# Piece-major DRAM layout for x, load waits of the first projections, and a reordered schedule on the Pool, Scalar, Vector and Tensor engines

A Trainium2 kernel in raw Bass, reviewed for correctness before it was run.

## The reference

~~~python
import numpy as np
import jax
import jax.numpy as jnp
def _softmax(x, axis=-1):
    return jax.nn.softmax(x, axis=axis)
def _gelu(x):
    return jax.nn.gelu(x, approximate=True)
def _silu(x):
    return jax.nn.silu(x)
def _sigmoid(x):
    return jax.nn.sigmoid(x)
def _layernorm(x, axis=-1, eps=1e-05):
    m = jnp.mean(x, axis=axis, keepdims=True)
    v = jnp.var(x, axis=axis, keepdims=True)
    return (x - m) / jnp.sqrt(v + eps)
def _scatter_add(tgt, idx, src, axis=0):
    return tgt.at[idx].add(src)
def _segment_sum(src, seg, n):
    return jax.ops.segment_sum(src, seg, n)
kernel_name = 'mk_conv_seq_d1_conv_nchw512_r4_563306'
def setup_inputs(seed: int=0):
    np.random.seed(seed)
    _w = jnp.asarray
    def _rec_inputs():
        import jax
        import jax.numpy as jnp
        _gk = jax.random.key(seed)
        x = -0.000125 + 0.9999 * jax.random.normal(jax.random.fold_in(_gk, 1), (16, 128, 16, 16), jnp.float32)
        return x
    x = _rec_inputs()
    def _L0_conv_setup():
        import jax, jax.numpy as jnp
        import numpy as np
        B, C, H, W, HEADS = (16, 128, 16, 16, 8)
        EPS = 1e-05
        key = jax.random.key(seed)
        ks = jax.random.split(key, 5)
        s = C ** (-0.5)
        return {'x': jax.random.normal(ks[0], (B, C, H, W), dtype=jnp.float32), 'Wq': jax.random.normal(ks[1], (C, C), dtype=jnp.float32) * s, 'Wk': jax.random.normal(ks[2], (C, C), dtype=jnp.float32) * s, 'Wv': jax.random.normal(ks[3], (C, C), dtype=jnp.float32) * s, 'Wo': jax.random.normal(ks[4], (C, C), dtype=jnp.float32) * s, 'gamma': jnp.ones((C,), dtype=jnp.float32), 'beta': jnp.zeros((C,), dtype=jnp.float32)}
    _L0_conv_all = _L0_conv_setup()
    _L0_conv_in = {k: v for k, v in _L0_conv_all.items() if k in ('Wq', 'Wk', 'Wv', 'Wo', 'gamma', 'beta')}
    del _L0_conv_all
    return {'x': x, 'L0_conv_Wq': _L0_conv_in['Wq'], 'L0_conv_Wk': _L0_conv_in['Wk'], 'L0_conv_Wv': _L0_conv_in['Wv'], 'L0_conv_Wo': _L0_conv_in['Wo'], 'L0_conv_gamma': _L0_conv_in['gamma'], 'L0_conv_beta': _L0_conv_in['beta']}
def reference(x, L0_conv_Wq, L0_conv_Wk, L0_conv_Wv, L0_conv_Wo, L0_conv_gamma, L0_conv_beta):
    import jax
    import jax.numpy as jnp
    def _L0_conv_ref(x, Wq, Wk, Wv, Wo, gamma, beta):
        import jax, jax.numpy as jnp
        import numpy as np
        B, C, H, W, HEADS = (16, 128, 16, 16, 8)
        EPS = 1e-05
        Bb, Cc, Hh, Ww = x.shape
        d = Cc // HEADS
        n = Hh * Ww
        def proj(Wt):
            return jnp.einsum('oc,bchw->bohw', Wt, x).reshape(Bb, HEADS, d, n)
        q = proj(Wq)
        k = proj(Wk)
        v = proj(Wv)
        k = jax.nn.softmax(k, axis=-2)
        context = jnp.einsum('bhdn,bhen->bhde', k, v)
        out = jnp.einsum('bhdn,bhde->bhen', q, context)
        out = out.reshape(Bb, Cc, Hh, Ww)
        out = jnp.einsum('oc,bchw->bohw', Wo, out)
        y = out + x
        mean = jnp.mean(y, axis=(0, 2, 3), keepdims=True)
        var = jnp.var(y, axis=(0, 2, 3), keepdims=True)
        yn = (y - mean) * jax.lax.rsqrt(var + EPS)
        return yn * gamma[None, :, None, None] + beta[None, :, None, None]
    def _gn(v, G=32, eps=1e-05):
        B_, C_, H_, W_ = v.shape
        g = v.reshape(B_, G, C_ // G, H_, W_)
        m = jnp.mean(g, axis=(2, 3, 4), keepdims=True)
        s = jnp.var(g, axis=(2, 3, 4), keepdims=True)
        return ((g - m) / jnp.sqrt(s + eps)).reshape(v.shape)
    def _ln_c(v, eps=1e-06):
        m = jnp.mean(v, axis=1, keepdims=True)
        s = jnp.var(v, axis=1, keepdims=True)
        return (v - m) / jnp.sqrt(s + eps)
    def _ln_t(v, eps=1e-05):
        m = jnp.mean(v, axis=-1, keepdims=True)
        s = jnp.var(v, axis=-1, keepdims=True)
        return (v - m) / jnp.sqrt(s + eps)
    def _to_tokens(v):
        B_, C_, H_, W_ = v.shape
        return v.reshape(B_, C_, H_ * W_).transpose(0, 2, 1)
    def _from_tokens(t, like):
        B_, C_, H_, W_ = like.shape
        return t.transpose(0, 2, 1).reshape(B_, C_, H_, W_)
    x = _L0_conv_ref(x, L0_conv_Wq, L0_conv_Wk, L0_conv_Wv, L0_conv_Wo, L0_conv_gamma, L0_conv_beta)
    return x
_drawn_inputs = setup_inputs
def setup_inputs(seed=0):
    import zlib
    import numpy as np
    out = dict(_drawn_inputs(seed))
    spreads = {'L0_conv_gamma': (1.0, 0.2), 'L0_conv_beta': (0.0, 0.1)}
    factors = {}
    for name, (base, spread) in spreads.items():
        noise = np.random.default_rng([zlib.crc32(name.encode()), seed]).standard_normal(out[name].shape)
        drawn = base * np.exp(spread * noise) if base else spread * noise
        out[name] = jnp.asarray(drawn.astype(out[name].dtype))
    for name, factor in factors.items():
        out[name] = (out[name] * factor).astype(out[name].dtype)
    return out
~~~

## The kernel before

This version passed the check below.

~~~python
from contextlib import ExitStack
import concourse.bass as bass
from concourse import mybir
ALU = mybir.AluOpType
ACT = mybir.ActivationFunctionType
AX = mybir.AxisListType
F32 = mybir.dt.float32
F32R = mybir.dt.float32r
B = 16
C = 128
N = 256
HEADS = 8
D = C // HEADS
CH = N // 128
T = 32
TILES = C // T
PAIRS = B // 2
PN = 2 * N
EPS = 1e-5
WHOLE = 4
LOW_BY_VECTOR = (4, 6)
IN_PSUM = 10
WARM_UP = 6
KV_BANK = [0, 1, 2, 3, 4, 5, 0, 1, 2, 3, 0, 1, 2, 3, 0, 1]
Y_BANK = {10: 4, 11: 4, 12: 2, 13: 2, 14: 3, 15: 0}
STORES = [
    (0, 1, [("vector", 0, 1)]),
    (4, 6, [("vector", 4, 6)]),
    (1, 2, [("vector", 1, 2)]),
    (8, 12, [("vector", 8, 10), ("scalar", 10, 12)]),
    (2, 4, [("vector", 2, 4)]),
    (12, 16, [("vector", 12, 14), ("vector", 14, 15), ("vector", 15, 16)]),
    (6, 8, [("scalar", 6, 8)]),
]
def attention_batchnorm(nc: bass.Bass, x, w, affine, out):
    with ExitStack() as ctx:
        def sb(name, shape, dt=F32):
            return ctx.enter_context(nc.sbuf_tensor(name, shape, dt))
        def ps(name, shape, dt=F32):
            return ctx.enter_context(nc.psum_tensor(name, shape, dt))
        def sem(name):
            return ctx.enter_context(nc.semaphore(name))
        w_sb = sb("w_sb", [C, 5 * C])
        wkv = w_sb[:, 0:2 * C]
        wq = w_sb[:, 2 * C:3 * C]
        wo = [w_sb[:, 3 * C:4 * C], w_sb[:, 4 * C:5 * C]]
        wkv_hi = sb("wkv_hi", [C, 2 * C], F32R)
        wkv_lo = sb("wkv_lo", [C, 2 * C], F32R)
        same_head = sb("same_head", [C, C])
        two_tiles = sb("two_tiles", [C, 2 * T])
        head_mask = sb("head_mask", [C, T])
        gamma_beta = sb("gamma_beta", [C, 2])
        x_sb = sb("x_sb", [C, B, N])
        y_sb = sb("y_sb", [C, B, N])
        x_hi = sb("x_hi", [C, B, N], F32R)
        x_lo = sb("x_lo", [C, B, N], F32R)
        k_max = sb("k_max", [128, B, CH * HEADS])
        probs = sb("probs", [128, B, CH, C])
        k_sum = sb("k_sum", [128, B, CH * HEADS])
        k_inv = sb("k_inv", [128, B, CH * HEADS])
        v_sb = sb("v_sb", [128, B, CH, C])
        ct_sb = sb("ct_sb", [C, B, T])
        u_sb = sb("u_sb", [C, B, C])
        a_hi = sb("a_hi", [C, B, C], F32R)
        a_lo = sb("a_lo", [C, B, C], F32R)
        stats = sb("stats", [C, (PAIRS + 1) * 6])
        mean_var = sb("mean_var", [C, 2])
        eps = sb("eps", [C, 1])
        std = sb("std", [C, 1])
        rstd = sb("rstd", [C, 1])
        mean_gamma = sb("mean_gamma", [C, 1])
        scale = sb("scale", [C, 1])
        shift = sb("shift", [C, 1])
        banks = ps("banks", [128, 8, 512])
        def kv_ps(lo, hi):
            return banks[:, KV_BANK[lo]:KV_BANK[lo] + hi - lo, :].rearrange("n b (g c) -> n b g c", g=CH)
        def own_bank(p):
            return 7 - p % 2 * 2
        def ct_ps(p):
            return banks[:, own_bank(p), 0:2 * T].rearrange("e (b d) -> e b d", b=2)
        def u_ps(p):
            first = min(own_bank(p), 6)
            return banks[:, first:first + 2, 128:256]
        def a_ps(p):
            return banks[:, own_bank(p), 256:512]
        def y_ps(lo, hi):
            bank = Y_BANK.get(lo, 4)
            first = (lo % 2) * N if bank == Y_BANK.get(lo ^ 1, 4) else 0
            return banks[:, bank, first:first + (hi - lo) * N].rearrange("c (b n) -> c b n", n=N)
        def y_source(lo, hi):
            return y_sb[:, lo:hi, :] if hi <= IN_PSUM else y_ps(lo, hi)
        wkv_landed = sem("wkv_landed")
        wqo_landed = sem("wqo_landed")
        affine_landed = sem("affine_landed")
        x_landed = [sem(f"x_landed{i}") for i in range(8)]
        mask_step = sem("mask_step")
        consts_ready = sem("consts_ready")
        w_hi_ready = sem("w_hi_ready")
        w_lo_ready = sem("w_lo_ready")
        x_hi_ready = sem("x_hi_ready")
        x_lo_ready = sem("x_lo_ready")
        x_lo_by_vector = sem("x_lo_by_vector")
        first_hi_ready = sem("first_hi_ready")
        first_lo_ready = sem("first_lo_ready")
        kv_ready = sem("kv_ready")
        max_ready = sem("max_ready")
        shift_ready = sem("shift_ready")
        exp_ready = sem("exp_ready")
        sum_ready = sem("sum_ready")
        inv_ready = sem("inv_ready")
        probs_ready = sem("probs_ready")
        v_ready = sem("v_ready")
        ct_ready = sem("ct_ready")
        ct_masked = sem("ct_masked")
        u_ready = sem("u_ready")
        u_copied = sem("u_copied")
        a_ready = sem("a_ready")
        a_hi_ready = sem("a_hi_ready")
        a_lo_ready = sem("a_lo_ready")
        y_ready = sem("y_ready")
        y_copied = sem("y_copied")
        x_placed = sem("x_placed")
        x_added = sem("x_added")
        y_counted = sem("y_counted")
        aggregated = sem("aggregated")
        rstd_ready = sem("rstd_ready")
        mean_gamma_ready = sem("mean_gamma_ready")
        affine_ready = sem("affine_ready")
        std_ready = sem("std_ready")
        out_by_vector = sem("out_by_vector")
        out_by_scalar = sem("out_by_scalar")
        stored = sem("stored")
        PIECES = [(0, 1), (1, 2), (2, 4), (4, 6), (6, 8), (8, 10), (10, 12), (12, 16)]
        block = ctx.enter_context(nc.Block())
        @block.sync
        def _(sp):
            for i, (lo, hi) in enumerate(PIECES):
                sp.dma_start(x_sb[:, lo:hi, :], x[:, lo:hi, :]).then_inc(x_landed[i], 16)
                if i == 5:
                    sp.dma_start(w_sb[:, 2 * C:5 * C], w[:, 2 * C:5 * C]).then_inc(wqo_landed, 16)
            sp.dma_start(gamma_beta[:, :], affine).then_inc(affine_landed, 16)
            vector_steps = scalar_steps = 0
            for lo, hi, made_by in STORES:
                for engine, _, _ in made_by:
                    if engine == "vector":
                        vector_steps += 1
                        sp.wait_ge(out_by_vector, vector_steps)
                    else:
                        scalar_steps += 1
                        sp.wait_ge(out_by_scalar, scalar_steps)
                sp.dma_start(out[:, lo:hi, :], y_sb[:, lo:hi, :]).then_inc(stored, 16)
            sp.wait_ge(stored, 16 * len(STORES))
        @block.gpsimd
        def _(pool):
            nc.gpsimd.memset(same_head[:, :], 1.0).then_inc(mask_step, 1)
            pool.wait_ge(mask_step, 1)
            blocks = same_head[:, :].rearrange("p (h d) -> p h d", d=D)
            nc.gpsimd.affine_select(out=blocks, in_=blocks, compare_op=ALU.is_ge, fill=0.0, base=0,
                                    pattern=[[-D, HEADS], [0, D]], channel_multiplier=1).then_inc(mask_step, 1)
            pool.wait_ge(mask_step, 2)
            nc.gpsimd.affine_select(out=blocks, in_=blocks, compare_op=ALU.is_ge, fill=0.0, base=D - 1,
                                    pattern=[[D, HEADS], [0, D]], channel_multiplier=-1).then_inc(mask_step, 1)
            pool.wait_ge(mask_step, 3)
            nc.gpsimd.tensor_tensor(two_tiles[:, :], same_head[:, 0:2 * T], same_head[:, 2 * T:4 * T],
                                    ALU.add).then_inc(mask_step, 1)
            pool.wait_ge(mask_step, 4)
            nc.gpsimd.tensor_tensor(head_mask[:, :], two_tiles[:, 0:T], two_tiles[:, T:2 * T],
                                    ALU.add).then_inc(consts_ready, 1)
            def split_lo(lo, hi):
                if lo < WHOLE:
                    pool.wait_ge(first_hi_ready, hi)
                else:
                    pool.wait_ge(x_hi_ready, hi - WHOLE)
                nc.gpsimd.tensor_tensor(x_lo[:, lo:hi, :], x_sb[:, lo:hi, :], x_hi[:, lo:hi, :].bitcast(F32),
                                        ALU.subtract).then_inc(first_lo_ready if lo < WHOLE else x_lo_ready, hi - lo)
            def normalise(lo, hi):
                pool.wait_ge(inv_ready, hi)
                inv = k_inv[:, lo:hi, :].rearrange("n b (h o) -> n (b h) o", o=1)
                heads = probs[:, lo:hi].rearrange("n b g (h d) -> n (b g h) d", d=D)
                nc.gpsimd.tensor_tensor(heads, heads, inv.to_broadcast([128, (hi - lo) * CH * HEADS, D]),
                                        ALU.mult).then_inc(probs_ready, hi - lo)
            def add_x(lo, hi):
                pool.wait_ge(y_copied, hi)
                nc.gpsimd.tensor_tensor(y_sb[:, lo:hi, :], y_sb[:, lo:hi, :], x_sb[:, lo:hi, :],
                                        ALU.add).then_inc(x_added, hi - lo)
            split_lo(0, 2)
            split_lo(2, 4)
            normalise(0, 1)
            split_lo(6, 8)
            normalise(1, 2)
            split_lo(8, 10)
            normalise(2, 4)
            split_lo(10, 12)
            split_lo(12, 14)
            normalise(4, 6)
            normalise(6, 8)
            split_lo(14, 16)
            add_x(0, 2)
            normalise(8, 10)
            normalise(10, 12)
            normalise(12, 14)
            add_x(2, 4)
            add_x(4, 6)
            normalise(14, 16)
            add_x(6, 8)
            add_x(8, 10)
        @block.scalar
        def _(act):
            act.dma_start(w_sb[:, 0:2 * C], w[:, 0:2 * C]).then_inc(wkv_landed, 16)
            nc.scalar.activation(std[:, :], nc.const_aps.tensor(0.0, [128, 1], F32), ACT.Exp)
            def split_hi(lo, hi):
                for i, (first, end) in enumerate(PIECES):
                    if lo <= first < hi or first <= lo < end:
                        act.wait_ge(x_landed[i], 16)
                nc.scalar.activation(x_hi[:, lo:hi, :], x_sb[:, lo:hi, :], ACT.Copy
                                     ).then_inc(first_hi_ready if lo < WHOLE else x_hi_ready, hi - lo)
            def exponentials(lo, hi):
                act.wait_ge(shift_ready, hi)
                nc.scalar.activation(probs[:, lo:hi], probs[:, lo:hi], ACT.Exp).then_inc(exp_ready, hi - lo)
            def copy_values(lo, hi):
                act.wait_ge(shift_ready, hi)
                nc.scalar.activation(v_sb[:, lo:hi], kv_ps(lo, hi)[:, :, :, C:2 * C], ACT.Copy
                                     ).then_inc(v_ready, hi - lo)
            def copy_u(lo, hi):
                act.wait_ge(u_ready, hi)
                nc.scalar.activation(u_sb[:, lo:hi, :], u_ps(lo // 2), ACT.Copy).then_inc(u_copied, hi - lo)
            def split_a_hi(lo, hi):
                act.wait_ge(a_ready, hi)
                nc.scalar.activation(a_hi[:, lo:hi, :], a_ps(lo // 2).rearrange("c (b o) -> c b o", b=2), ACT.Copy
                                     ).then_inc(a_hi_ready, hi - lo)
            def copy_y(lo, hi):
                act.wait_ge(y_ready, hi)
                nc.scalar.activation(y_sb[:, lo:hi, :], y_ps(lo, hi), ACT.Copy).then_inc(y_copied, hi - lo)
            def place_x(lo, hi):
                if lo == IN_PSUM:
                    act.wait_ge(y_copied, IN_PSUM)
                else:
                    act.wait_ge(v_ready, min(hi + 1, B) // 2 * 2)
                nc.scalar.activation(y_ps(lo, hi), x_sb[:, lo:hi, :], ACT.Copy).then_inc(x_placed, hi - lo)
            split_hi(0, 2)
            split_hi(2, 4)
            exponentials(0, 1)
            copy_values(0, 1)
            split_hi(4, 6)
            exponentials(1, 2)
            split_hi(6, 8)
            copy_values(1, 2)
            split_hi(8, 10)
            split_hi(10, 12)
            exponentials(2, 4)
            copy_values(2, 4)
            split_hi(12, 14)
            split_hi(14, 16)
            copy_values(4, 6)
            copy_u(0, 2)
            copy_values(6, 8)
            exponentials(4, 6)
            split_a_hi(0, 2)
            exponentials(6, 8)
            copy_u(2, 4)
            copy_values(8, 10)
            exponentials(8, 10)
            split_a_hi(2, 4)
            copy_y(0, 2)
            exponentials(10, 12)
            copy_values(10, 12)
            copy_u(4, 6)
            split_a_hi(4, 6)
            exponentials(12, 14)
            copy_y(2, 4)
            copy_u(6, 8)
            split_a_hi(6, 8)
            copy_values(12, 14)
            copy_u(8, 10)
            copy_y(4, 6)
            exponentials(14, 16)
            split_a_hi(8, 10)
            copy_u(10, 12)
            copy_y(6, 8)
            copy_values(14, 16)
            split_a_hi(10, 12)
            copy_u(12, 14)
            copy_y(8, 10)
            place_x(10, 12)
            split_a_hi(12, 14)
            copy_u(14, 16)
            place_x(12, 14)
            place_x(14, 15)
            split_a_hi(14, 16)
            place_x(15, 16)
            act.wait_ge(aggregated, 1)
            nc.scalar.activation(std[:, :], mean_var[:, 1:2], ACT.Sqrt, bias=eps[:, 0:1]).then_inc(std_ready, 1)
            act.wait_ge(affine_ready, 2)
            for engine, lo, hi in (step for _, _, made_by in STORES for step in made_by):
                if engine == "scalar":
                    nc.scalar.activation(y_sb[:, lo:hi, :], y_source(lo, hi), ACT.Identity,
                                         bias=shift[:, 0:1], scale=scale[:, 0:1]).then_inc(out_by_scalar, 1)
        @block.vector
        def _(dve):
            nc.vector.memset(eps[:, :], EPS)
            def split_w_hi():
                dve.wait_ge(wkv_landed, 16)
                nc.vector.tensor_copy(wkv_hi[:, :], wkv).then_inc(w_hi_ready, 1)
            def split_w_lo():
                dve.wait_ge(w_hi_ready, 1)
                nc.vector.tensor_tensor(wkv_lo[:, :], wkv, wkv_hi[:, :].bitcast(F32),
                                        ALU.subtract).then_inc(w_lo_ready, 1)
            def split_lo(lo, hi):
                dve.wait_ge(x_hi_ready, hi - WHOLE)
                nc.vector.tensor_tensor(x_lo[:, lo:hi, :], x_sb[:, lo:hi, :], x_hi[:, lo:hi, :].bitcast(F32),
                                        ALU.subtract).then_inc(x_lo_by_vector, hi - lo)
            def keys(lo, hi):
                return kv_ps(lo, hi)[:, :, :, 0:C].rearrange("n b g (h d) -> n (b g) h d", d=D)
            def largest_keys(lo, hi):
                dve.wait_ge(kv_ready, hi)
                nc.vector.tensor_reduce(k_max[:, lo:hi, :], keys(lo, hi), AX.X, ALU.max).then_inc(max_ready, hi - lo)
            def shift_keys(lo, hi):
                dve.wait_ge(max_ready, hi)
                largest = k_max[:, lo:hi, :].rearrange("n b (g h o) -> n (b g) h o", g=CH, o=1)
                nc.vector.tensor_tensor(probs[:, lo:hi].rearrange("n b g (h d) -> n (b g) h d", d=D),
                                        keys(lo, hi), largest.to_broadcast([128, (hi - lo) * CH, HEADS, D]),
                                        ALU.subtract).then_inc(shift_ready, hi - lo)
            def sum_heads(lo, hi):
                dve.wait_ge(exp_ready, hi)
                nc.vector.tensor_reduce(k_sum[:, lo:hi, :], probs[:, lo:hi].rearrange("n b g (h d) -> n (b g h) d", d=D),
                                        AX.X, ALU.add).then_inc(sum_ready, hi - lo)
            def invert_sums(lo, hi):
                dve.wait_ge(sum_ready, hi)
                nc.vector.reciprocal(k_inv[:, lo:hi, :], k_sum[:, lo:hi, :]).then_inc(inv_ready, hi - lo)
            def mask_context(lo, hi):
                dve.wait_ge(ct_ready, hi)
                if lo == 0:
                    dve.wait_ge(consts_ready, 1)
                mask = head_mask[:, :].rearrange("e (o d) -> e o d", o=1).to_broadcast([C, hi - lo, T])
                nc.vector.tensor_tensor(ct_sb[:, lo:hi, :], ct_ps(lo // 2), mask, ALU.mult).then_inc(ct_masked, hi - lo)
            def split_a_lo(lo, hi):
                dve.wait_ge(a_hi_ready, hi)
                nc.vector.tensor_tensor(a_lo[:, lo:hi, :], a_ps(lo // 2).rearrange("c (b o) -> c b o", b=2),
                                        a_hi[:, lo:hi, :].bitcast(F32), ALU.subtract).then_inc(a_lo_ready, hi - lo)
            entries = iter(range(PAIRS + 1))
            def count_y(lo, hi):
                if hi <= IN_PSUM:
                    dve.wait_ge(x_added, hi)
                else:
                    dve.wait_ge(y_ready, hi)
                entry = next(entries)
                nc.vector.bn_stats(stats[:, entry * 6:(entry + 1) * 6],
                                   y_source(lo, hi).rearrange("c b n -> c (b n)")).then_inc(y_counted, 1)
            split_w_hi()
            split_w_lo()
            largest_keys(0, 1)
            shift_keys(0, 1)
            largest_keys(1, 2)
            sum_heads(0, 1)
            shift_keys(1, 2)
            invert_sums(0, 1)
            split_lo(4, 6)
            sum_heads(1, 2)
            largest_keys(2, 4)
            invert_sums(1, 2)
            shift_keys(2, 4)
            largest_keys(4, 6)
            sum_heads(2, 4)
            mask_context(0, 2)
            invert_sums(2, 4)
            shift_keys(4, 6)
            largest_keys(6, 8)
            shift_keys(6, 8)
            mask_context(2, 4)
            largest_keys(8, 10)
            shift_keys(8, 10)
            sum_heads(4, 6)
            invert_sums(4, 6)
            sum_heads(6, 8)
            split_a_lo(0, 2)
            invert_sums(6, 8)
            largest_keys(10, 12)
            split_a_lo(2, 4)
            shift_keys(10, 12)
            mask_context(4, 6)
            largest_keys(12, 14)
            sum_heads(8, 10)
            mask_context(6, 8)
            invert_sums(8, 10)
            shift_keys(12, 14)
            sum_heads(10, 12)
            split_a_lo(4, 6)
            invert_sums(10, 12)
            sum_heads(12, 14)
            mask_context(8, 10)
            invert_sums(12, 14)
            largest_keys(14, 16)
            split_a_lo(6, 8)
            shift_keys(14, 16)
            count_y(0, 2)
            mask_context(10, 12)
            split_a_lo(8, 10)
            sum_heads(14, 16)
            invert_sums(14, 16)
            mask_context(12, 14)
            split_a_lo(10, 12)
            count_y(2, 4)
            mask_context(14, 16)
            count_y(4, 6)
            count_y(6, 8)
            split_a_lo(12, 14)
            count_y(8, 10)
            count_y(10, 12)
            split_a_lo(14, 16)
            count_y(12, 14)
            count_y(14, 15)
            count_y(15, 16)
            dve.wait_ge(y_counted, PAIRS + 1)
            nc.vector.bn_aggr(mean_var[:, :], stats[:, :]).then_inc(aggregated, 1)
            dve.wait_ge(aggregated, 1)
            dve.wait_ge(affine_landed, 16)
            nc.vector.tensor_tensor(mean_gamma[:, :], mean_var[:, 0:1], gamma_beta[:, 0:1],
                                    ALU.mult).then_inc(mean_gamma_ready, 1)
            dve.wait_ge(std_ready, 1)
            nc.vector.reciprocal(rstd[:, :], std[:, :]).then_inc(rstd_ready, 1)
            dve.wait_ge(rstd_ready, 1)
            nc.vector.tensor_tensor(scale[:, :], rstd[:, :], gamma_beta[:, 0:1], ALU.mult).then_inc(affine_ready, 1)
            dve.wait_ge(mean_gamma_ready, 1)
            nc.vector.scalar_tensor_tensor(out=shift[:, :], in0=mean_gamma[:, :], scalar=rstd[:, 0:1],
                                           in1=gamma_beta[:, 1:2], op0=ALU.mult, op1=ALU.subtract,
                                           reverse1=True).then_inc(affine_ready, 1)
            dve.wait_ge(affine_ready, 2)
            for engine, lo, hi in (step for _, _, made_by in STORES for step in made_by):
                if engine == "vector":
                    nc.vector.tensor_scalar(y_sb[:, lo:hi, :], y_source(lo, hi), scale[:, 0:1], shift[:, 0:1],
                                            ALU.mult, ALU.add).then_inc(out_by_vector, 1)
        @block.tensor
        def _(pe):
            def bank_free(image):
                before = [j for j in range(image) if KV_BANK[j] == KV_BANK[image]]
                if before:
                    pe.wait_ge(v_ready, before[-1] // 2 * 2 + 2)
            def project_whole(i):
                if i == 0:
                    pe.wait_ge(wkv_landed, 16)
                pe.wait_ge(x_landed[i], 16)
                for g in range(CH):
                    last = nc.tensor.matmul(kv_ps(i, i + 1)[:, 0, g, :], x_sb[:, i, g * 128:(g + 1) * 128], wkv,
                                            start=g == 0, stop=True, skip_group_check=True)
                last.then_inc(kv_ready, 1)
            def project_pass(i, xs, ws, start, stop):
                for g in range(CH):
                    last = nc.tensor.matmul(kv_ps(i, i + 1)[:, 0, g, :], xs[:, i, g * 128:(g + 1) * 128], ws[:, :],
                                            start=start and g == 0, stop=stop, skip_group_check=True)
                return last
            def project_hi(i):
                bank_free(i)
                pe.wait_ge(x_hi_ready, i + 1 - WHOLE)
                if i == WHOLE:
                    pe.wait_ge(w_hi_ready, 1)
                project_pass(i, x_hi, wkv_hi, True, False)
                if i == WHOLE:
                    pe.wait_ge(w_lo_ready, 1)
                project_pass(i, x_hi, wkv_lo, False, False)
            def project_lo(i):
                first, end = LOW_BY_VECTOR
                if first <= i < end:
                    pe.wait_ge(x_lo_by_vector, i + 1 - first)
                else:
                    pe.wait_ge(x_lo_ready, i + 1 - end)
                project_pass(i, x_lo, wkv_hi, False, True).then_inc(kv_ready, 1)
            def context(lo, hi):
                pe.wait_ge(probs_ready, hi)
                pe.wait_ge(v_ready, hi)
                if lo == 2:
                    pe.wait_ge(v_ready, 6)
                elif lo >= 4:
                    pe.wait_ge(a_lo_ready, lo - 2)
                for i in range(lo, hi):
                    for g in range(CH):
                        for t in range(TILES):
                            row = (t - (i - lo)) % TILES * T
                            last = nc.tensor.matmul(ct_ps(lo // 2)[row:row + T, i - lo, :],
                                                    v_sb[:, i, g, t * T:(t + 1) * T], probs[:, i, g, t * T:(t + 1) * T],
                                                    start=g == 0, stop=g == CH - 1, tile_position=(0, row),
                                                    skip_group_check=True)
                last.then_inc(ct_ready, hi - lo)
            def times_wo(lo, hi):
                pe.wait_ge(ct_masked, hi)
                if lo == 0:
                    pe.wait_ge(wqo_landed, 16)
                else:
                    pe.wait_ge(u_copied, lo)
                for i in range(lo, hi):
                    for t in range(TILES):
                        row = (t - (i - lo)) % TILES * T
                        last = nc.tensor.matmul(u_ps(lo // 2)[t * T:(t + 1) * T, i - lo, :], ct_sb[row:row + T, i, :],
                                                wo[i - lo][row:row + T, :], start=True, stop=True,
                                                tile_position=(row, t * T), skip_group_check=True)
                last.then_inc(u_ready, hi - lo)
            def times_wq(lo, hi):
                pe.wait_ge(u_copied, hi)
                nc.tensor.matmul(a_ps(lo // 2), wq, u_sb[:, lo:hi, :].rearrange("d b o -> d (b o)"),
                                 start=True, stop=True).then_inc(a_ready, hi - lo)
            def y_pass(lo, hi, a, xs, start, stop):
                for i in range(lo, hi):
                    last = nc.tensor.matmul(y_ps(lo, hi)[:, i - lo, :], a[:, i, :], xs[:, i, :],
                                            start=start and i == lo, stop=stop, skip_group_check=True)
                return last
            def apply_hi(lo, hi):
                pe.wait_ge(a_hi_ready, hi)
                if lo < WHOLE:
                    pe.wait_ge(first_lo_ready, hi)
                if lo == 0:
                    pe.wait_ge(v_ready, 6)
                elif lo < IN_PSUM:
                    pe.wait_ge(y_copied, lo)
                else:
                    pe.wait_ge(x_placed, hi - IN_PSUM)
                y_pass(lo, hi, a_hi, x_hi, lo < IN_PSUM, False)
                y_pass(lo, hi, a_hi, x_lo, False, False)
            def apply_lo(lo, hi):
                pe.wait_ge(a_lo_ready, hi)
                y_pass(lo, hi, a_lo, x_hi, False, True).then_inc(y_ready, hi - lo)
            zeros = nc.const_aps.tensor(0.0, [128, 128], F32)
            for _ in range(WARM_UP):
                nc.tensor.matmul(banks[:, 7, 0:128], zeros, zeros, start=True, stop=True)
            project_whole(0)
            project_whole(1)
            project_whole(2)
            project_whole(3)
            project_hi(4)
            project_hi(5)
            project_lo(4)
            project_hi(6)
            project_lo(5)
            project_hi(7)
            project_lo(6)
            project_lo(7)
            context(0, 2)
            project_hi(8)
            project_hi(9)
            project_lo(8)
            project_lo(9)
            times_wo(0, 2)
            context(2, 4)
            times_wq(0, 2)
            times_wo(2, 4)
            project_hi(10)
            project_hi(11)
            apply_hi(0, 2)
            project_lo(10)
            times_wq(2, 4)
            project_lo(11)
            project_hi(12)
            apply_lo(0, 2)
            project_hi(13)
            project_lo(12)
            project_lo(13)
            context(4, 6)
            context(6, 8)
            times_wo(4, 6)
            apply_hi(2, 4)
            project_hi(14)
            times_wq(4, 6)
            project_lo(14)
            apply_lo(2, 4)
            project_hi(15)
            times_wo(6, 8)
            context(8, 10)
            project_lo(15)
            times_wq(6, 8)
            apply_hi(4, 6)
            times_wo(8, 10)
            apply_lo(4, 6)
            context(10, 12)
            times_wq(8, 10)
            apply_hi(6, 8)
            times_wo(10, 12)
            apply_lo(6, 8)
            context(12, 14)
            times_wq(10, 12)
            apply_hi(8, 10)
            times_wo(12, 14)
            apply_lo(8, 10)
            context(14, 16)
            times_wq(12, 14)
            times_wo(14, 16)
            apply_hi(10, 12)
            times_wq(14, 16)
            apply_lo(10, 12)
            apply_hi(12, 14)
            apply_lo(12, 14)
            apply_hi(14, 15)
            apply_hi(15, 16)
            apply_lo(14, 15)
            apply_lo(15, 16)
def kernel(x, L0_conv_Wq, L0_conv_Wk, L0_conv_Wv, L0_conv_Wo, L0_conv_gamma, L0_conv_beta):
    import numpy as np
    import concourse.bacc as bacc
    from concourse.bass_utils import run_bass_kernel_spmd
    x = np.asarray(x)
    shape = x.shape
    wo = np.asarray(L0_conv_Wo).T
    arrays = {
        "x_dram": np.ascontiguousarray(x.reshape(B, C, N).transpose(1, 0, 2)),
        "w_dram": np.concatenate([np.asarray(L0_conv_Wk).T, np.asarray(L0_conv_Wv).T, np.asarray(L0_conv_Wq),
                                  wo, np.concatenate([wo[T:], wo[:T]], axis=0)], axis=1),
        "affine_dram": np.stack([np.asarray(L0_conv_gamma), np.asarray(L0_conv_beta)], axis=1),
    }
    nc = bacc.Bacc("TRN2", target_bir_lowering=False, num_devices=1)
    args = [nc.dram_tensor(n, a.shape, mybir.dt.from_np(a.dtype), kind="ExternalInput").ap()
            for n, a in arrays.items()]
    args.append(nc.dram_tensor("out_dram", (C, B, N), F32, kind="ExternalOutput").ap())
    attention_batchnorm(nc, *args)
    result = run_bass_kernel_spmd(nc, [arrays], core_ids=[0])
    return result.results[0]["out_dram"].transpose(1, 0, 2).reshape(shape)
~~~

## The change

The change stores x in DRAM one load piece after another, so that each input DMA reads a single contiguous block whose per-channel runs are `(hi - lo) * N` elements long. `PIECES` becomes a module constant shared by the host packing and the kernel, and each whole-precision projection waits only for the piece that brings in its image. The instruction order on four engines is also rearranged so that work whose inputs arrive early runs ahead of work that would stall the queue. The arithmetic is unchanged.

~~~diff
--- before.py
+++ after.py
@@ -16,8 +16,9 @@
 TILES = C // T
 PAIRS = B // 2
 PN = 2 * N
 EPS = 1e-5
+PIECES = [(0, 1), (1, 2), (2, 4), (4, 6), (6, 8), (8, 10), (10, 12), (12, 16)]
 WHOLE = 4
 LOW_BY_VECTOR = (4, 6)
 IN_PSUM = 10
 WARM_UP = 6
@@ -129,14 +130,14 @@
         std_ready = sem("std_ready")
         out_by_vector = sem("out_by_vector")
         out_by_scalar = sem("out_by_scalar")
         stored = sem("stored")
-        PIECES = [(0, 1), (1, 2), (2, 4), (4, 6), (6, 8), (8, 10), (10, 12), (12, 16)]
         block = ctx.enter_context(nc.Block())
         @block.sync
         def _(sp):
             for i, (lo, hi) in enumerate(PIECES):
-                sp.dma_start(x_sb[:, lo:hi, :], x[:, lo:hi, :]).then_inc(x_landed[i], 16)
+                piece = x[lo * C * N:hi * C * N].rearrange("(c b n) -> c b n", c=C, n=N)
+                sp.dma_start(x_sb[:, lo:hi, :], piece).then_inc(x_landed[i], 16)
                 if i == 5:
                     sp.dma_start(w_sb[:, 2 * C:5 * C], w[:, 2 * C:5 * C]).then_inc(wqo_landed, 16)
             sp.dma_start(gamma_beta[:, :], affine).then_inc(affine_landed, 16)
             vector_steps = scalar_steps = 0
@@ -184,10 +185,10 @@
                 nc.gpsimd.tensor_tensor(y_sb[:, lo:hi, :], y_sb[:, lo:hi, :], x_sb[:, lo:hi, :],
                                         ALU.add).then_inc(x_added, hi - lo)
             split_lo(0, 2)
             split_lo(2, 4)
+            split_lo(6, 8)
             normalise(0, 1)
-            split_lo(6, 8)
             normalise(1, 2)
             split_lo(8, 10)
             normalise(2, 4)
             split_lo(10, 12)
@@ -197,10 +198,10 @@
             split_lo(14, 16)
             add_x(0, 2)
             normalise(8, 10)
             normalise(10, 12)
+            add_x(2, 4)
             normalise(12, 14)
-            add_x(2, 4)
             add_x(4, 6)
             normalise(14, 16)
             add_x(6, 8)
             add_x(8, 10)
@@ -239,14 +240,14 @@
                 nc.scalar.activation(y_ps(lo, hi), x_sb[:, lo:hi, :], ACT.Copy).then_inc(x_placed, hi - lo)
             split_hi(0, 2)
             split_hi(2, 4)
             exponentials(0, 1)
+            split_hi(4, 6)
+            split_hi(6, 8)
+            exponentials(1, 2)
             copy_values(0, 1)
-            split_hi(4, 6)
-            exponentials(1, 2)
-            split_hi(6, 8)
+            split_hi(8, 10)
             copy_values(1, 2)
-            split_hi(8, 10)
             split_hi(10, 12)
             exponentials(2, 4)
             copy_values(2, 4)
             split_hi(12, 14)
@@ -255,39 +256,39 @@
             copy_u(0, 2)
             copy_values(6, 8)
             exponentials(4, 6)
             split_a_hi(0, 2)
+            copy_u(2, 4)
             exponentials(6, 8)
-            copy_u(2, 4)
             copy_values(8, 10)
             exponentials(8, 10)
             split_a_hi(2, 4)
             copy_y(0, 2)
-            exponentials(10, 12)
             copy_values(10, 12)
             copy_u(4, 6)
+            exponentials(10, 12)
             split_a_hi(4, 6)
             exponentials(12, 14)
             copy_y(2, 4)
             copy_u(6, 8)
+            copy_values(12, 14)
             split_a_hi(6, 8)
-            copy_values(12, 14)
             copy_u(8, 10)
             copy_y(4, 6)
             exponentials(14, 16)
             split_a_hi(8, 10)
             copy_u(10, 12)
             copy_y(6, 8)
+            split_a_hi(10, 12)
             copy_values(14, 16)
-            split_a_hi(10, 12)
             copy_u(12, 14)
             copy_y(8, 10)
             place_x(10, 12)
             split_a_hi(12, 14)
             copy_u(14, 16)
             place_x(12, 14)
+            split_a_hi(14, 16)
             place_x(14, 15)
-            split_a_hi(14, 16)
             place_x(15, 16)
             act.wait_ge(aggregated, 1)
             nc.scalar.activation(std[:, :], mean_var[:, 1:2], ACT.Sqrt, bias=eps[:, 0:1]).then_inc(std_ready, 1)
             act.wait_ge(affine_ready, 2)
@@ -350,14 +351,14 @@
             split_w_lo()
             largest_keys(0, 1)
             shift_keys(0, 1)
             largest_keys(1, 2)
+            shift_keys(1, 2)
             sum_heads(0, 1)
-            shift_keys(1, 2)
+            split_lo(4, 6)
+            largest_keys(2, 4)
+            sum_heads(1, 2)
             invert_sums(0, 1)
-            split_lo(4, 6)
-            sum_heads(1, 2)
-            largest_keys(2, 4)
             invert_sums(1, 2)
             shift_keys(2, 4)
             largest_keys(4, 6)
             sum_heads(2, 4)
@@ -369,40 +370,40 @@
             mask_context(2, 4)
             largest_keys(8, 10)
             shift_keys(8, 10)
             sum_heads(4, 6)
+            split_a_lo(0, 2)
             invert_sums(4, 6)
             sum_heads(6, 8)
-            split_a_lo(0, 2)
             invert_sums(6, 8)
             largest_keys(10, 12)
             split_a_lo(2, 4)
             shift_keys(10, 12)
             mask_context(4, 6)
+            sum_heads(8, 10)
             largest_keys(12, 14)
-            sum_heads(8, 10)
+            invert_sums(8, 10)
             mask_context(6, 8)
-            invert_sums(8, 10)
             shift_keys(12, 14)
             sum_heads(10, 12)
             split_a_lo(4, 6)
             invert_sums(10, 12)
             sum_heads(12, 14)
+            invert_sums(12, 14)
             mask_context(8, 10)
-            invert_sums(12, 14)
             largest_keys(14, 16)
             split_a_lo(6, 8)
             shift_keys(14, 16)
             count_y(0, 2)
             mask_context(10, 12)
+            count_y(2, 4)
             split_a_lo(8, 10)
             sum_heads(14, 16)
             invert_sums(14, 16)
             mask_context(12, 14)
+            count_y(4, 6)
             split_a_lo(10, 12)
-            count_y(2, 4)
             mask_context(14, 16)
-            count_y(4, 6)
             count_y(6, 8)
             split_a_lo(12, 14)
             count_y(8, 10)
             count_y(10, 12)
@@ -437,9 +438,11 @@
                     pe.wait_ge(v_ready, before[-1] // 2 * 2 + 2)
             def project_whole(i):
                 if i == 0:
                     pe.wait_ge(wkv_landed, 16)
-                pe.wait_ge(x_landed[i], 16)
+                for k, (first, _) in enumerate(PIECES):
+                    if first == i:
+                        pe.wait_ge(x_landed[k], 16)
                 for g in range(CH):
                     last = nc.tensor.matmul(kv_ps(i, i + 1)[:, 0, g, :], x_sb[:, i, g * 128:(g + 1) * 128], wkv,
                                             start=g == 0, stop=True, skip_group_check=True)
                 last.then_inc(kv_ready, 1)
@@ -526,10 +529,10 @@
             project_whole(3)
             project_hi(4)
             project_hi(5)
             project_lo(4)
+            project_lo(5)
             project_hi(6)
-            project_lo(5)
             project_hi(7)
             project_lo(6)
             project_lo(7)
             context(0, 2)
@@ -542,16 +545,16 @@
             times_wq(0, 2)
             times_wo(2, 4)
             project_hi(10)
             project_hi(11)
+            project_lo(10)
+            project_lo(11)
+            times_wq(2, 4)
             apply_hi(0, 2)
-            project_lo(10)
-            times_wq(2, 4)
-            project_lo(11)
             project_hi(12)
-            apply_lo(0, 2)
             project_hi(13)
             project_lo(12)
+            apply_lo(0, 2)
             project_lo(13)
             context(4, 6)
             context(6, 8)
             times_wo(4, 6)
@@ -597,9 +600,9 @@
     x = np.asarray(x)
     shape = x.shape
     wo = np.asarray(L0_conv_Wo).T
     arrays = {
-        "x_dram": np.ascontiguousarray(x.reshape(B, C, N).transpose(1, 0, 2)),
+        "x_dram": np.concatenate([x.reshape(B, C, N)[lo:hi].transpose(1, 0, 2).reshape(-1) for lo, hi in PIECES]),
         "w_dram": np.concatenate([np.asarray(L0_conv_Wk).T, np.asarray(L0_conv_Wv).T, np.asarray(L0_conv_Wq),
                                   wo, np.concatenate([wo[T:], wo[:T]], axis=0)], axis=1),
         "affine_dram": np.stack([np.asarray(L0_conv_gamma), np.asarray(L0_conv_beta)], axis=1),
     }
~~~

## The check

The check is the build for the chip, then a run in the instruction-level simulator with its race detector on. The run must end, and the outputs must be finite and agree with the reference within bounds. The ways it can end:

A. it passes
B. a data race: two accesses to the same memory (SBUF, PSUM or DRAM) that nothing orders, a PSUM bank conflict among them
C. a semaphore race: a wait that different increments can meet, or an increment or clear that is not ordered with a wait and can change what the wait sees
D. deadlock or hang: instructions wait on each other for ever, whether the build finds the cycle, the simulator stops, or the run times out
E. NaN or inf turns up in an output or on the way
F. wrong values: finite, but they differ from the reference by more than the check allows
G. a read of memory that was never written or still holds another tile's data, or an access out of bounds
H. the build refuses the kernel: no space, an operand or instruction that the hardware rules do not allow, or a check of the builder such as low-precision accumulation
I. the chip stops the program with an error

## The review, before the run

**Input layout.** The host packs `x.reshape(B, C, N)[lo:hi].transpose(1, 0, 2).reshape(-1)` per piece. The pieces tile 0..16 in order, so piece (lo, hi) starts at `lo * C * N`. The device slices the same range and views it as `"(c b n) -> c b n"` with c=128, n=256. Sizes and order match `x_sb[:, lo:hi, :]`, including b=1 and b=4. A 1-D DRAM tensor is new here, but slicing and splitting it is ordinary.

**Load waits.** `project_whole` now waits on pieces 0, 1 and 2 for images 0, 1 and 2. Image 3 has no wait of its own; piece (2, 4) was awaited by the same queue one call earlier. The old wait of image 3 on `x_landed[3]` covered (4, 6), which PE never reads from `x_sb`. Pool and Vector reach `x_sb` through `first_hi_ready` or `x_hi_ready`, raised after ACT waited for the piece.

**Counter order.** Each compute semaphore is raised by one engine, so an exchange is harmful to the counts only if images leave ascending order.
- `kv_ready`: `project_lo` runs 4, 5, 6, …, 15.
- `x_lo_ready`: (6,8), (8,10), …, (14,16).
- `exp_ready`, `v_ready`, `u_copied`, `a_hi_ready`, `y_copied`, `probs_ready`, `x_added`: all ascending.
- `sum_ready` can reach 2 before `invert_sums(0, 1)` waits for 1. The increments are in order, so image 0 is covered.
- `count_y` still consumes nine entries in the same order.

**PSUM reuse.** These edges are waits, not queue positions.
- Banks 0–3: `bank_free` gives images 6/7 v≥2, 8/9 v≥4, 10/11 v≥8, 12/13 v≥10, 14/15 v≥12. `copy_values` waits on `shift_ready`, so Vector's reads are also finished.
- Bank 5: image 5 is released to `context(2, 4)` by v≥6.
- Banks 5 and 7: context → mask → wo → copy_u → wq → a_hi → a_lo → next context, closed by `a_lo_ready >= lo - 2`.
- Bank 6: `u_copied >= lo`.
- Bank 4: v≥6 for the first apply, then `y_copied >= lo`, then `place_x(10, 12)` at y_copied≥10.
- Banks 2, 3 and 0: `place_x` waits for v≥14, 16 and 16.

The Trainium skill's PSUM page says a start matmul clears the written bits of its whole bank over the quadrants written. The newly interleaved accumulations (apply for 0–1 in bank 4; projections 12–13 in banks 2–3) never share a bank.

**Deadlock, the least trusted area.** The moved queues were traced together.
- ACT runs `split_hi(4, 6)` and `split_hi(6, 8)` before `exponentials(1, 2)`. They need only loads, while shift 2 needs kv 2.
- Vector's `sum_heads(1, 2)` needs exp 2, which needs shift 2, issued four steps earlier.
- Pool's `split_lo(6, 8)` before `normalise(0, 1)` needs x_hi≥4, which ACT reaches without probs.
- PE: `times_wq(2, 4)` needs u_copied 4, and ACT reaches `copy_u(2, 4)` after a_ready 2, raised earlier on PE. Then `project_hi(12)` needs v≥10, reached without y. `apply_lo(0, 2)` needs a_lo 2, from `split_a_lo(0, 2)` after exp 6.
- `copy_values(10, 12)` follows `copy_y(0, 2)`; shift 12 needs a_hi 4, already issued. `project_hi(14)` needs v≥12 and comes later on PE.
- Late `count_y(2, 4)` precedes `split_a_lo(8, 10)`: x_added 4 needs y_copied 4 and inv 12, both earlier.
- `count_y(4, 6)` precedes `split_a_lo(10, 12)`: x_added 6 needs y_copied 6 and inv 14, both earlier.
- `split_a_hi(14, 16)` precedes `place_x(14, 15)`: a_ready 16 follows `apply_hi(10, 12)`, which needs only a_hi 12 and x_placed 2.

No cycle remains.

**SBUF and numerics.** `probs` passes Vector → ACT → Vector → Pool → PE through waits. `y_sb` passes ACT → Pool → Vector likewise. Sizes, dtypes and formulas are unchanged.

Chances: A 94%, B 2%, C 0.5%, D 1.5%, E 0.2%, F 0.6%, G 0.4%, H 0.7%, I 0.1%.

Forecast: A.

## The result

The version passed the check. It also gave the right result on a Trainium2 chip.

## Which parts matter

Each of these was run through the same check:

- the change without its part at lines 188 to 260 (from `normalise(0, 1)`) of the kernel before: passed the check
- the change without its part at lines 441 to 601 (from `pe.wait_ge(x_landed[i], 16)`) of the kernel before: was refused by the build ("IndexError: slice (Some(0), Some(32768), None) for dimension 0 is out of range [0, 128] for [128, 16, 256] /   line 611, in kernel: attention_batchnorm(nc, *args) /   line 135, in attention_batchnorm: @block.sync")

## Why

**Layout of x.** Host and device now share the rule in `PIECES`. The host emits each piece as channel, image, position. The device takes `x[lo * C * N:hi * C * N]` and views it as `"(c b n) -> c b n"` with `c=C, n=N`. The pieces tile images 0 to 15 without gaps, so the offsets agree. For piece (2, 4) the slice is 65536 to 131072, or 128 × 2 × 256 elements.

The run that left out the part at lines 441 to 601 restored the old packing but kept the new slice. The build refused it with "slice (Some(0), Some(32768), None) for dimension 0 is out of range [0, 128] for [128, 16, 256]". The bound 32768 is 1 × 128 × 256, the end of the first piece. So the packing and the slice belong together. A quieter slip would be a packing without `transpose(1, 0, 2)`. The sizes would still match, one-image pieces would be right, and larger pieces would mix channels with images (not run).

**Load waits.** `if first == i:` waits on pieces 0, 1 and 2 for images 0, 1 and 2. Image 3 matches no piece. It is covered because `project_whole(2)` precedes it on the same queue and waited for all of piece (2, 4). Calling `project_whole(3)` first would read `x_sb` with no wait on its piece (not run). The old wait of image 3 was on the later piece (4, 6), so removing it loses nothing.

**Counters.** Every compute semaphore touched by the moves is raised by one engine, and images still rise in order. `pe.wait_ge(x_lo_ready, i + 1 - end)` shows why this matters: image 11 needs 6, and Pool reaches 6 with `split_lo(10, 12)`. If Pool ran (12, 14) ahead of (10, 12), the count would reach 6 with the wrong data in place (not run).

**Vector against Pool.** On Vector, `invert_sums(12, 14)` still stands before `count_y(2, 4)` and `count_y(4, 6)`, both of which moved earlier. On Pool, `normalise(10, 12)` precedes `add_x(2, 4)`, and `normalise(12, 14)` precedes `add_x(4, 6)`. Every `inv_ready` value Pool needs on the way is therefore raised before Vector blocks on `x_added`.

The run without lines 188 to 260 put `normalise(12, 14)` back ahead of `add_x(2, 4)` and passed. Vector's new order meets that need as well, because it raises `inv_ready` to 14 before `count_y(2, 4)`.

A slip would be `count_y(6, 8)` placed before `invert_sums(14, 16)`. On Vector the waiter would then stand ahead of the raise of `inv_ready` to 16. On Pool, `normalise(14, 16)`, which needs that value, stands ahead of `add_x(6, 8)`. Each engine would wait for the other (not run).

**PSUM.** Reuse is held by waits inside the helpers, which the change left as they were and which travel with their calls, among them `bank_free`, `a_lo_ready` at `lo - 2`, `u_copied` at `lo`, `y_copied` at `lo`, the `v_ready >= 6` waits of `context(2, 4)` and `apply_hi(0, 2)`, and the waits in `place_x`. Running `project_lo(10)` and `project_lo(11)` before `apply_hi(0, 2)` touches banks 0 and 1, while the apply uses bank 4.

**Not settled.** No run isolates the Tensor order, because the run that reverted it stopped in the build for the layout. The Vector order and the later Scalar moves were never left out. No time is shown, so whether the new order is faster is open.

## On a chip

The version also gave the right result on a Trainium2 chip, so this pass was borne out there. By the Trainium skill's PSUM page, written bits stay as an earlier kernel left them, and a bank collision needs two engines, or two TensorE writes from different row tiles of one tiling mode, at one bank and quadrant at the same time; nothing printed here says how far a simulator pass settles either. One right run does not measure how much timing margin there is.

## The review in hindsight

The forecast was right. The deciding step was to separate orderings held by semaphores from orderings held by queue position: "These edges are waits, not queue positions." For the orderings held by semaphores, that reduced the reorder to two questions, whether counters still rise in image order and whether any wait stands ahead of its own cause. Both were answered with numbers. The layout was closed by matching `lo * C * N` against the host concatenation.

One link was thin. For `count_y(4, 6)` the review says "x_added 6 needs y_copied 6 and inv 14, both earlier". That is a queue position for inv 14 on Vector, but `y_copied` is raised on Scalar. The full chain goes through `copy_y(4, 6)`, which on Scalar follows `split_a_hi(6, 8)` and `copy_u(8, 10)`. On the Tensor queue it goes through `apply_lo(4, 6)`. It closes because Vector's `split_a_lo(4, 6)` and `mask_context(8, 10)` stand before the wait. The conclusion holds, but that path deserved to be written out.

## What to carry to other kernels

When a host layout and a device slice change together, recompute each offset and the axis order on both sides. The build here caught a shape mismatch, but a wrong order of equal size would need a comparison of values. When instructions move within queues, check that each counter still rises in the order its waiters assume, and follow every moved wait through all engines back to its causes. A guard written as a wait inside a moved helper moves with it, but it still has to be checked for counter order, for deadlock and for accumulation groups that come to share a bank; an access covered only by an earlier wait on the same queue, like image 3 here, depends on that order.
